# A change to a kernel

A Trainium2 kernel in raw Bass. Each change is traced through the code before it is run; then its result is given, and at the end why.

## The inputs

From the reference program:

~~~python
kernel_name = 'mk_early_fusion_d1_tok_img1024_r4_a06761'
~~~

The reference program's inputs, by name, type and shape:

~~~text
x: float32 [16, 3, 96, 96]
txt: float32 [16, 77, 256]
L0_tok_ln1_g: float32 [768]
L0_tok_ln1_b: float32 [768]
L0_tok_W_proj: float32 [768, 256]
L0_tok_b_proj: float32 [256]
L0_tok_ln2_g: float32 [256]
L0_tok_ln2_b: float32 [256]
L0_tok_cls_token: float32 [1, 1, 256]
L0_tok_pos_emb: float32 [1, 37, 256]
L0_attn_w_attn: float32 [768, 256]
L0_attn_w_proj: float32 [256, 256]
L0_ffn_gate_w: float32 [256, 8]
L0_ffn_w1: float32 [8, 256, 1024]
L0_ffn_b1: float32 [8, 1024]
L0_ffn_w2: float32 [8, 1024, 256]
L0_ffn_b2: float32 [8, 256]
~~~

## The kernel

This version passes the check below. Parts that the changes do not touch are left out, as marked.

~~~python
from contextlib import ExitStack
import concourse.bass as bass
from concourse import mybir
ALU = mybir.AluOpType
ACT = mybir.ActivationFunctionType
AX = mybir.AxisListType
F32 = mybir.dt.float32
BF16 = mybir.dt.bfloat16
F32R = mybir.dt.float32r
I32 = mybir.dt.int32
U32 = mybir.dt.uint32
LN_EPS = 1e-5
MASKED = -1e30
def loop_by(unroll, eng, count, step):
    rest = count % unroll
    for n in range(unroll + rest):
        step(n, n % unroll)
    with eng.Fori(1, count // unroll) as i:
        for n in range(rest, rest + unroll):
            step(unroll * i + n, n % unroll)
def fusion_program(nc, x, txt, ln1_g, ln1_b, w_patch, b_patch, ln2_g, ln2_b, cls_token, pos_emb,
                   w_attn, w_proj, gate_w, w1, b1, w2, b2, out):
    B, C, HH, _ = x.shape
    S, E = txt.shape[1:]
    PS = 16
    G = HH // PS
    T = 1 + G * G + S
    R = B * G
    PD = C * PS * PS
    PC = PD // 128
    EC = E // 128
    H, DK = 16, E // 16
    X, _, F = w1.shape
    FC = F // 128
    SLOT = 128
    NBLK = (B * T + X * (SLOT - 1)) // SLOT
    NBLK += NBLK % 2
    NFULL = -(-B * T // SLOT)
    RES = E
    NOBODY = 1 << 20
    RING = 4
    PIECES = 3
    HG = 4
    NG = H // HG
    PAIRS = 4
    HALF = B // 2
    TILES = G
    WP = G // 2
    PROJ, LOGITS = EC * T, EC * T + E
    token_rows = nc.dram_tensor("token_rows", [B * T, 2 * E], F32)
    patch_rows = nc.dram_tensor("patch_rows", [G, R, E], F32)
    out_rows = out.rearrange("b t d -> (b t) d")
    with ExitStack() as ctx:
        def sb(name, shape, dt=F32):
            return ctx.enter_context(nc.sbuf_tensor(name, shape, dt))
        def sem(name):
            return ctx.enter_context(nc.semaphore(name))
# ... lines 58 to 64 left out
        def carver(room):
            taken = [0]
            def carve(width):
                taken[0] += width
                assert taken[0] <= room.shape[1]
                return room[:, taken[0] - width:taken[0]]
            return carve
# ... lines 72 to 88 left out
        WORK = 5120
        work = sb("work", [128, WORK])
        carve = carver(work[:, :])
        xn = carve(2 * E).rearrange("p (s n) -> p s n", s=2)[0:T]
        xnT = carve(2 * EC * T).rearrange("p (s k t) -> p s k t", s=2, k=EC)
        v_pad = carve(2 * H * 2 * DK).rearrange("p (s g u d) -> p s g u d", s=2, g=H // 2, u=4)[0:T]
        q_sb = carve(EC * T).rearrange("p (c t) -> p c t", c=EC)
# ... lines 96 to 122 left out
        before = sb("before", [T, T], BF16)
# ... lines 124 to 178 left out
        bank = [ctx.enter_context(nc.psum_tensor(f"bank{i}", [128, 512], F32)) for i in range(8)]
# ... lines 180 to 225 left out
        xn_ready = sem("xn_ready")
        xnT_ps = sem("xnT_ps")
        xnT_copied = sem("xnT_copied")
        qk_ps = sem("qk_ps")
        q_copied = sem("q_copied")
        k_copied = sem("k_copied")
        v_ps = sem("v_ps")
        v_copied = sem("v_copied")
# ... lines 234 to 240 left out
        pv_ps = sem("pv_ps")
        rsum_done = sem("rsum_done")
        o_done = sem("o_done")
        proj_ps = sem("proj_ps")
# ... lines 245 to 285 left out
        PATCH_LOADS = 16 * (PC // C)
        Z_LOADS = 16 * 5
        ROW_LOADS = 16 * 2 * WP
        def attention_steps(eng, step):
            for s in range(PEELED):
                step(s, s % 2)
            with eng.Fori(2, B // 2 - 1) as i:
                step(2 * i, 0)
                step(2 * i + 1, 1)
            for s in range(B - 2, B + 2):
                step(s, s % 2)
        def tag(eng, first, last):
            shape = [T, B, last - first, NBLK]
            return eng.tensor_tensor(tagged[:, :, first:last, :], in_blk[:, :, :].unsqueeze(2).to_broadcast(shape),
                                     tags[:, :, first:last].unsqueeze(3).to_broadcast(shape), ALU.mult)
        def entry(n):
            return n if not isinstance(n, int) or 0 <= n < B else None
        def early(index, least):
            return isinstance(index, int) and index < least
# ... lines 305 to 327 left out
            def store_tile(t):
                sp.wait_ge(pz_done, t + 1)
                sp.dma_start(patch_rows[t], pz[:, t, :]).then_inc(st_patch[t % 2], 16)
            def place_tile(t):
                a, u = t // WP, t % WP
                sp.wait_ge(st_patch[t % 2], 16 * (t // 2 + 1))
                for v in range(2):
                    w = 1 + 2 * u + v
                    sp.dma_start(rows[w:w + G * (G - 1) + 1:G, a * HALF:(a + 1) * HALF, :],
                                 patch_rows[t, v * half:(v + 1) * half, :].rearrange("(b h) e -> h b e", h=G))\
                      .then_inc(ld_rows[a], 16)
# ... lines 339 to 349 left out
            def keep(b, par):
                sp.wait_ge(x2n_ready, b + 1)
                sp.dma_start(token_rows[bass.ds(b * T, T), :], x2[:, par, :]).then_inc(st_x2[par], 16)
# ... lines 353 to 360 left out
                if k >= RING:
                    sp.wait_ge(hid_ps, 2 * (k - RING + 1))
                sp.dma_start(w1_now[:, k % RING], w1[bass.ds(e, 1)].rearrange("e (k p) f -> p (e k) f", p=128))\
                    .then_inc(ld_w1[k % RING], 16)
        @block.gpsimd
        def _(pool):
            pool.memset(ident[:, :], 0.0).then_inc(pool_chain, 1)
            pool.memset(ident_bf[:, :], 0.0).then_inc(pool_chain, 1)
            pool.memset(mask_bf[:, :, :], 0.0).then_inc(pool_chain, 1)
            pool.memset(before[:, :], 1.0).then_inc(pool_chain, 1)
            pool.memset(ones_bf[:, :], 1.0).then_inc(pool_const, 1)
            pool.memset(chosen_bf[:, :, :], 0.0)
            pool.memset(ones_f[:, :], 1.0).then_inc(pool_const, 1)
            pool.memset(v_pad[:, :, :, :, :], 0.0).then_inc(v_zero, 1)
            pool.memset(ones_pair[:, :, :], 0.0).then_inc(v_zero, 1)
            pool.memset(minus_half[:, :], -0.5)
            pool.memset(eps[:, :], LN_EPS).then_inc(pool_const, 1)
            pool.memset(head_of[:, :], 1.0).then_inc(pool_chain, 1)
            pool.wait_ge(pool_chain, 5)
            pool.affine_select(out=ident[:, :], in_=ident[:, :], compare_op=ALU.not_equal, fill=1.0,
                               base=0, pattern=[[-1, 128]], channel_multiplier=1).then_inc(pool_const, 1)
            pool.affine_select(out=ident_bf[:, :], in_=ident_bf[:, :], compare_op=ALU.not_equal, fill=1.0,
                               base=0, pattern=[[-1, T]], channel_multiplier=1).then_inc(pool_const, 1)
            pool.affine_select(out=mask_bf[:, :, :], in_=mask_bf[:, :, :], compare_op=ALU.is_ge, fill=MASKED,
                               base=0, pattern=[[0, HG], [-1, T]], channel_multiplier=1).then_inc(pool_const, 1)
            pool.affine_select(out=before[:, :], in_=before[:, :], compare_op=ALU.is_gt, fill=0.0,
                               base=0, pattern=[[1, T]], channel_multiplier=-1).then_inc(pool_const, 1)
            pool.affine_select(out=head_of[:, :], in_=head_of[:, :], compare_op=ALU.is_ge, fill=0.0,
                               base=0, pattern=[[-DK, H // EC]], channel_multiplier=1).then_inc(pool_chain, 1)
            pool.wait_ge(pool_chain, 6)
            pool.affine_select(out=head_of[:, :], in_=head_of[:, :], compare_op=ALU.is_ge, fill=0.0,
                               base=DK - 1, pattern=[[DK, H // EC]], channel_multiplier=-1).then_inc(pool_const, 1)
            pool.iota(expert_no[:, :], pattern=[[1, X]], base=0, channel_multiplier=0,
                      allow_small_or_imprecise_dtypes=True).then_inc(pool_const, 1)
            pool.iota(filled[:, :], pattern=[[SLOT, NFULL]], base=0, channel_multiplier=0,
                      allow_small_or_imprecise_dtypes=True).then_inc(pool_const, 1)
            pool.iota(blk_no[:, :], pattern=[[1, NBLK]], base=0, channel_multiplier=0,
                      allow_small_or_imprecise_dtypes=True).then_inc(pool_const, 1)
            pool.iota(slot_no[:, :], pattern=[[1, SLOT]], base=0, channel_multiplier=0,
                      allow_small_or_imprecise_dtypes=True).then_inc(pool_const, 1)
            pool.iota(tags[:, :, 0], pattern=[[1, B]], base=1, channel_multiplier=0,
                      allow_small_or_imprecise_dtypes=True).then_inc(pool_const, 1)
            pool.iota(tags[:, :, 1], pattern=[[0, B]], base=0, channel_multiplier=1,
                      allow_small_or_imprecise_dtypes=True).then_inc(pool_const, 1)
            def rstd(mv, rs, chain, base):
                n, m, _ = mv.shape
                pool.tensor_tensor(rs[:, :, 1], mv[:, :, 1], eps[0:n, 0:m], ALU.add).then_inc(chain, 1)
                pool.wait_ge(chain, base + 1)
                return pool.tensor_tensor(rs[:, :, 0], rs[:, :, 1], minus_half[0:n, 0:m], ALU.pow)
            def patch_rstd(w):
                pool.wait_ge(px_stats, w + 1)
                rstd(pmv[:, w:w + 1, :], prs[:, w:w + 1, :], px_pool, w).then_inc(px_rstd, 1)
            def tile_rstd(t):
                pool.wait_ge(pz_stats, t + 1)
                rstd(zmv[:, t:t + 1, :], zrs[:, t:t + 1, :], pz_pool, t).then_inc(pz_rstd, 1)
            def add_ln2_b(u):
                pool.tensor_tensor(pos_bc[:, u, :], pos_bc[:, u, :], ln2_b_bc, ALU.add).then_inc(posb_done, 1)
            for w in range(G - 1):
                patch_rstd(w)
            pool.wait_ge(v_zero, 2)
            for v in range(2):
                ins = pool.memset(ones_pair[:, v, v * DK:(v + 1) * DK], 1.0)
            ins.then_inc(v_ones, 1)
            pool.wait_ge(ld_z, Z_LOADS)
            add_ln2_b(0)
            tile_rstd(0)
            patch_rstd(G - 1)
            add_ln2_b(1)
            add_ln2_b(2)
            for t in range(1, TILES - 2):
                tile_rstd(t)
            def ln1_rstd(n):
                g = slice(LN1_GROUPS[n].start, LN1_GROUPS[n].stop)
                pool.wait_ge(ln1_stats, n + 1)
                rstd(mv1[:, g, :], rs1[:, g, :], ln1_pool, 2 * n).then_inc(ln1_pool, 1)
                pool.wait_ge(ln1_pool, 2 * n + 2)
            def normalise(n, par):
                pool.tensor_tensor(xn[:, par, :], rows[:, n, :],
                                   mv1[:, n, 0:1].to_broadcast([T, E]), ALU.subtract).then_inc(xn_scaled, 1)
                pool.wait_ge(xn_scaled, n - 1)
                pool.tensor_tensor(xn[:, par, :], xn[:, par, :],
                                   rs1[:, n, 0:1].to_broadcast([T, E]), ALU.mult).then_inc(xn_ready, 1)
            for n in range(LN1_EARLY):
                ln1_rstd(n)
                tile_rstd(TILES - 2 + n)
            pool.wait_ge(xn_ready, LN1_EARLY)
            def attention(s, par):
                ahead, b = entry(s + 2), entry(s - 1)
                if ahead is not None:
                    pool.wait_ge(xnT_ps, s + 1)
                    normalise(ahead, par)
                if isinstance(s, int) and s + LN1_EARLY < len(LN1_GROUPS):
                    ln1_rstd(s + LN1_EARLY)
                if b is not None:
                    pool.wait_ge(ln2_stats, b + 1)
                    rstd(mv2[:, 1 - par:2 - par, :], rs2[:, 1 - par:2 - par, :], ln2_pool, b).then_inc(ln2_rstd, 1)
            attention_steps(pool, attention)
            last_row = pool.to_reg(B * T - 1)
            def load_block(k):
                if k >= RING:
                    pool.wait_ge(blk_done, k - RING + 1)
                pool.indirect_dma_start(
                    out=blk_in[:, k % RING, :], out_offset=None, in_=token_rows[:, :],
                    in_offset=bass.IndirectOffsetOnAxis(ap=from_row[:, k:k + 1].bitcast(U32), axis=0))\
                    .then_inc(ld_blk[k % RING], 16)
            def store_block(k):
                pool.wait_ge(blk_done, k + 1)
                pool.indirect_dma_start(
                    out=out_rows, out_offset=bass.IndirectOffsetOnAxis(ap=to_row[:, k:k + 1].bitcast(U32), axis=0),
                    in_=blk_out[:, k % 2, :], in_offset=None,
                    bounds_check=last_row, oob_is_err=False).then_inc(st_out[k % 2], 16)
            pool.wait_ge(in_blk_done, 1)
            tag(pool, 0, 2).then_inc(tokens_tagged, 1)
            for par in range(2):
                pool.wait_ge(st_x2[par], 8 * B)
            pool.wait_ge(from_row_done, 1)
            for k in range(RING):
                load_block(k)
            pool.wait_ge(to_row_done, 1)
            for k in range(NBLK):
                if k + RING < NBLK:
                    load_block(k + RING)
                store_block(k)
            for par in range(2):
                pool.wait_ge(st_out[par], 16 * (NBLK // 2))
        @block.scalar
        def _(act):
            for n, vec in enumerate((ln1_g, ln1_b)):
                act.dma_start(ln_rows[2 * n:2 * n + 2, :], vec.rearrange("(u n) -> u n", u=PC // C)).then_inc(ld_ln, 16)
            for u in range(PC // C):
                act.dma_start(w_patch_sb.rearrange("k (c u) e -> k u c e", c=C)[:, u],
                              w_patch.rearrange("(u k c) e -> u k c e", u=PC // C, c=C)[u]).then_inc(ld_patch, 16)
            act.wait_ge(pool_const, 3)
            act.activation(unused[:, :], eps[0:1, 0:1], ACT.Identity)
            act.wait_ge(pg_ready, 1)
            def patch_evict(w):
                par = w % 2
                act.wait_ge(px_T, w + 1)
                for c in range(PC):
                    src = bank[2 * par + c // 3][:, (c % 3) * R:(c % 3 + 1) * R]
                    ins = act.activation(pxT[:, c, w // 2, :, w % 2, :], src.rearrange("p (a r) -> p a r", a=2),
                                         ACT.Identity, bias=pg[:, c // 2, 1, c % 2:c % 2 + 1],
                                         scale=pg[:, c // 2, 0, c % 2:c % 2 + 1])
                ins.then_inc(px_Tcopied, 1)
            for w in range(G):
                patch_evict(w)
            def keep_wT(g):
                act.wait_ge(wT_ps, g + 1)
                dst = w_attnT[:, :, g * 256:(g + 1) * 256] if g < 3 else w_projT[:, :, :]
                act.activation(dst, bank[6 + g % 2][:, :].rearrange("p (k n) -> p k n", k=EC), ACT.Copy)\
                   .then_inc(wT_copied, 1)
            for g in range(4):
                keep_wT(g)
            act.wait_ge(wT_ps, 5)
            act.activation(b1T[:, :], bank[6][:, 0:X * FC], ACT.Copy).then_inc(wT_copied, 1)
            act.wait_ge(v_ones, 1)
            act.wait_ge(pairs_known, 1)
            A, V, OX = bank[0], bank[1], bank[7]
            def copy_xnT(n, par):
                act.wait_ge(xnT_ps, n + 1)
                if not early(n, 2):
                    act.wait_ge(v_ps, n - 1)
                act.activation(xnT[:, par, :, :], OX[:, 0:EC * T].rearrange("p (k t) -> p k t", k=EC),
                               ACT.Copy).then_inc(xnT_copied, 1)
            def copy_q(n):
                act.wait_ge(qk_ps, n + 1)
                if not early(n, 1):
                    act.wait_ge(scores_ps, NG * n)
                act.activation(q_sb, A[:, 0:EC * T].rearrange("p (c t) -> p c t", c=EC), ACT.Copy)\
                   .then_inc(q_copied, 1)
            def copy_k(n, v):
                act.activation(k_pair[:, :, v, :], A[:, EC * T:2 * EC * T].rearrange("p (c t) -> p c t", c=EC),
                               ACT.Identity, scale=in_pair[:, v:v + 1]).then_inc(k_copied, 1)
            def copy_v(n, par):
                act.wait_ge(v_ps, n + 1)
                if not early(n, 2):
                    act.wait_ge(pv_ps, n - 1)
                act.activation(v_pad[:, par, :, 0:4:3, :],
                               V[0:T, 0:E].rearrange("p (g v d) -> p g v d", g=H // 2, v=2), ACT.Copy)\
                   .then_inc(v_copied, 1)
            copy_xnT(0, 0)
            copy_q(0)
            copy_k(0, 0)
            copy_k(0, 1)
            copy_v(0, 0)
            copy_xnT(1, 1)
            def attention(s, par):
                f, n, m, r = entry(s), entry(s + 1), entry(s + 2), entry(s - 2)
                def copy_pT(g):
                    act.wait_ge(pT_ps, NG * f + g + 1)
                    if g == 0 and not early(f, 1):
                        act.wait_ge(pv_ps, f)
                    act.activation(probsT[:, g, :, :, :],
                                   bank[2 + g][0:T, 0:HG * T].rearrange("p (c v t) -> p c v t", c=EC, v=2),
                                   ACT.Copy).then_inc(pT_copied, 1)
                def exponentiate(g):
                    act.wait_ge(shifted, NG * f + g + 1)
                    act.activation(probs[:, g, :, :], probs[:, g, :, :], ACT.Exp, scale=float(DK) ** -0.5)\
                       .then_inc(exp_done, 1)
                if r is not None:
                    act.wait_ge(x2T_ps, r + 1)
                    if not early(r, 1):
                        act.wait_ge(logit_ps, r)
                    act.activation(x2T[:, :, :], A[:, 0:EC * T].rearrange("p (k t) -> p k t", k=EC),
                                   ACT.Copy).then_inc(x2T_copied, 1)
                if f is not None:
                    exponentiate(0)
                    exponentiate(1)
                    copy_pT(0)
                    exponentiate(2)
                    copy_pT(1)
                    exponentiate(3)
                    copy_pT(2)
                if m is not None:
                    copy_xnT(m, par)
                if f is not None:
                    copy_pT(3)
                if n is not None:
                    copy_q(n)
                    copy_k(n, 0)
                    copy_k(n, 1)
                    copy_v(n, 1 - par)
            attention_steps(act, attention)
            for n, part in enumerate((slice(0, B - 1), slice(B - 1, B))):
                act.wait_ge(l_shifted, n + 1)
                act.activation(lexp[:, part, :], lexp[:, part, :], ACT.Exp).then_inc(l_exp, 1)
            act.activation(unused[:, :], ones_f[0:1, 0:1], ACT.Gelu)
            act.wait_ge(blk_ex_done, 1)
            def upper_w2(k, e):
                for c in range(0, FC, FC // 2):
                    part = slice(c, c + FC // 2)
                    act.activation(w2_up[:, part, :], w2_sb[:, bass.ds(e, 1), part, :], ACT.Copy)\
                       .then_inc(w2_upper, 1)
            def expert(k, par, last=False):
                e = act.value_load(blk_ex[0:1, bass.ds(k, 1)], min_val=0, max_val=X - 1)
                if early(k, 1):
                    upper_w2(k, e)
                for c in range(FC):
                    if c % 4 == 0:
                        act.wait_ge(hid_ps, 2 * k + c // 4 + 1)
                        if not early(k, 2):
                            act.wait_ge(act_split, k - 1)
                    ins = act.activation(actT[:, par, c, :],
                                         bank[2 * par + c // 4][:, c % 4 * 128:(c % 4 + 1) * 128],
                                         ACT.Gelu, bias=b1T[:, bass.ds(e * FC + c, 1)])
                    if c % 4 == 3:
                        ins.then_inc(gelu_done, 1)
                if not early(k, 1) and not last:
                    act.wait_ge(y_ps, k)
                    upper_w2(k, e)
            for e in range(X):
                act.wait_ge(ld_w2[e], 16)
            loop_by(2, act, NBLK - 1, expert)
            expert(NBLK - 1, 1, last=True)
        @block.tensor
        def _(pe):
            pe.wait_ge(pool_const, 7)
            def patch_T(w):
                par = w % 2
                pe.wait_ge(px_norm, w + 1)
                if w >= 2:
                    pe.wait_ge(px_Tcopied, w - 1)
                for c in range(PC):
                    ins = pe.transpose(bank[2 * par + c // 3][:, (c % 3) * R:(c % 3 + 1) * R],
                                       pxn[:, par, c * 128:(c + 1) * 128], ident[0:R, 0:R])
                ins.then_inc(px_T, 1)
            def patch_mm(t):
                a, u = t // WP, t % WP
                pe.wait_ge(px_Tcopied, 2 * u + 2)
                if t >= 2:
                    pe.wait_ge(pz_biased, t - 1)
                for c in range(PC):
                    ins = pe.matmul(bank[4 + t % 2][0:R, 0:E],
                                    pxT[:, c, u, a, :, :].rearrange("p v r -> p (v r)"), w_patch_sb[:, c, :],
                                    start=(c == 0), stop=(c == PC - 1))
                ins.then_inc(pz_ps, 1)
            def weight_T(g):
                if g == 0:
                    pe.wait_ge(ld_nat, 32)
                if g >= 2:
                    pe.wait_ge(wT_copied, g - 1)
                for k in range(EC):
                    for i in range(2):
                        ins = pe.transpose(bank[6 + g % 2][:, k * 256 + i * 128:k * 256 + (i + 1) * 128],
                                           w_nat[:, 2 * g + i, k * 128:(k + 1) * 128], ident[:, :])
                ins.then_inc(wT_ps, 1)
            pe.wait_ge(ld_ln, 32)
            for c in range(C):
                ins = pe.transpose(bank[7][:, 4 * c:4 * c + 4], ln_rows.rearrange("r (k c) -> r c k", c=C)[:, c, :],
                                   ident[0:4, 0:4])
            ins.then_inc(pg_ps, 1)
            patch_T(0)
            patch_T(1)
            patch_T(2)
            pe.wait_ge(ld_patch, PATCH_LOADS)
            patch_mm(0)
            patch_T(3)
            patch_T(4)
            patch_mm(1)
            patch_T(5)
            patch_mm(2)
            pe.wait_ge(pg_ready, 1)
            weight_T(0)
            patch_mm(3)
            weight_T(1)
            patch_mm(4)
            weight_T(2)
            weight_T(3)
            pe.wait_ge(wT_copied, 3)
            pe.wait_ge(ld_const, 32)
            pe.transpose(bank[6][:, 0:X * FC], b1_nat[:, :], ident[0:X * FC, 0:X * FC]).then_inc(wT_ps, 1)
            patch_mm(5)
            pe.wait_ge(wT_copied, 5)
            A, V, O, OX = bank[0], bank[1], bank[6], bank[7]
            def norm_T(n, par):
                pe.wait_ge(xn_ready, n + 1)
                for k in range(EC):
                    ins = pe.transpose(OX[:, k * T:(k + 1) * T], xn[:, par, k * 128:(k + 1) * 128],
                                       ident[0:T, 0:T])
                ins.then_inc(xnT_ps, 1)
            def project_qk(n, par):
                pe.wait_ge(xnT_copied, n + 1)
                for m in range(2 * EC):
                    for k in range(EC):
                        ins = pe.matmul(A[:, m * T:(m + 1) * T], w_attnT[:, k, m * 128:(m + 1) * 128],
                                        xnT[:, par, k, :], start=(k == 0), stop=(k == EC - 1))
                ins.then_inc(qk_ps, 1)
            def project_v(n, par):
                for k in range(EC):
                    ins = pe.matmul(V[0:T, 0:E], xnT[:, par, k, :], w_attnT[:, k, 2 * E:3 * E],
                                    start=(k == 0), stop=(k == EC - 1))
                ins.then_inc(v_ps, 1)
            def mask(g):
                pe.matmul(bank[2 + g][0:T, 0:HG * T], ident_bf[:, :],
                          mask_bf[:, :, :].rearrange("p h t -> p (h t)"), start=True, stop=False)
            picks = chosen_bf[:, :, :].rearrange("p b x -> p (b x)")
            def early_ranks():
                pe.wait_ge(chosen_done, 1)
                pe.wait_ge(pT_copied, NG * B)
                pe.matmul(bank[4][0:T, 0:B * X], before[:, :], picks, start=True, stop=False)
                for d in range(1, B):
                    pe.matmul(bank[4][0:T, d * X:B * X], ones_bf[:, :], picks[:, 0:(B - d) * X],
                              start=False, stop=False)
                pe.matmul(bank[5][0:T, 0:B * X], ones_bf[:, :], picks, start=True, stop=False)\
                  .then_inc(early_ranks_ps, 1)
            norm_T(0, 0)
            pe.wait_ge(px_Tcopied, G)
            project_qk(0, 0)
            project_v(0, 0)
            norm_T(1, 1)
            pe.wait_ge(pz_biased, TILES)
            for g in range(NG):
                mask(g)
            pe.wait_ge(v_ones, 1)
            def attention(s, par):
                f, n, m, b, r = entry(s), entry(s + 1), entry(s + 2), entry(s - 1), entry(s - 2)
                def probs_T(g):
                    pe.wait_ge(exp_done, NG * f + g + 1)
                    for i in range(HG):
                        ins = pe.transpose(bank[2 + g][0:T, i * T:(i + 1) * T], probs[:, g, i, :], ident[0:T, 0:T])
                    ins.then_inc(pT_ps, 1)
                def next_mask(g):
                    pe.wait_ge(pT_copied, NG * f + g + 1)
                    mask(g)
                if r is not None:
                    if f is not None:
                        pe.wait_ge(k_copied, 2 * f + 2)
                    pe.wait_ge(x2n_ready, r + 1)
                    for k in range(EC):
                        ins = pe.transpose(A[:, k * T:(k + 1) * T], x2[:, par, k * 128:(k + 1) * 128],
                                           ident[0:T, 0:T])
                    ins.then_inc(x2T_ps, 1)
                if f is not None:
                    pe.wait_ge(q_copied, f + 1)
                    pe.wait_ge(k_copied, 2 * f + 2)
                    for c in range(EC):
                        for j in range(PAIRS):
                            rows_j = slice(32 * j, 32 * j + 32)
                            ins = pe.matmul(bank[2 + j][0:T, c * 2 * T:(c + 1) * 2 * T], q_sb[rows_j, c, :],
                                            k_pair[rows_j, c, :, :].rearrange("p v t -> p (v t)"),
                                            start=False, stop=(c == EC - 1))
                            if c == EC - 1:
                                ins.then_inc(scores_ps, 1)
                if r is not None:
                    pe.wait_ge(x2T_copied, r + 1)
                    if b is not None:
                        pe.wait_ge(o_done, b + 1)
                    for k in range(EC):
                        ins = pe.matmul(O[0:T, LOGITS:LOGITS + X], x2T[:, k, :], gate_sb[:, k, :],
                                        start=(k == 0), stop=(k == EC - 1))
                    ins.then_inc(logit_ps, 1)
                if b is not None:
                    pe.wait_ge(o_done, b + 1)
                    if f is None:
                        pe.wait_ge(logit_kept, r + 1)
                    for k in range(EC):
                        ins = pe.matmul(O[0:T, PROJ:PROJ + E], oT[:, k, :], w_projT[:, k, :],
                                        start=(k == 0), stop=(k == EC - 1))
                    ins.then_inc(proj_ps, 1)
                if n is not None:
                    project_qk(n, 1 - par)
                    if f is not None:
                        pe.wait_ge(v_copied, f + 1)
                    project_v(n, 1 - par)
                if f is not None:
                    probs_T(0)
                if f is not None:
                    probs_T(1)
                if m is not None:
                    pe.wait_ge(xnT_copied, s + 2)
                    if b is not None:
                        pe.wait_ge(rsum_done, b + 1)
                    norm_T(m, par)
                if f is not None:
                    probs_T(2)
                    probs_T(3)
                    if n is not None:
                        for g in range(NG - 1):
                            next_mask(g)
                    pe.wait_ge(pT_copied, NG * (f + 1))
                    if b is not None:
                        pe.wait_ge(resid_done, b + 1)
                    if r is not None:
                        pe.wait_ge(logit_kept, r + 1)
                    pe.wait_ge(v_copied, f + 1)
                    if m is not None:
                        pe.wait_ge(xnT_copied, m + 1)
                    for v in range(2):
                        for j in range(PAIRS):
                            out = OX[32 * j:32 * j + 32, EC * T:2 * EC * T]
                            ins = pe.matmul(out, ones_pair[:, v, :], probsT[:, j, :, v, :],
                                            start=(v == 0), stop=(v == 1), skip_group_check=True)
                    ins.then_inc(sums_ps, 1)
                    for c in range(EC):
                        for v in range(2):
                            for j in range(PAIRS):
                                out = O[32 * j:32 * j + 32, c * T:(c + 1) * T]
                                ins = pe.matmul(out, v_pad[:, par, PAIRS * c + j, 2 * v:2 * v + 2, :]
                                                .rearrange("p u d -> p (u d)"), probsT[:, j, c, v, :],
                                                start=(c == 0 and v == 0), stop=(v == 1), skip_group_check=True)
                    ins.then_inc(pv_ps, 1)
                    if n is not None:
                        next_mask(NG - 1)
                if b is not None and f is None:
                    early_ranks()
            attention_steps(pe, attention)
            pe.wait_ge(chosen_done, 2)
            last = slice((B - 1) * X, B * X)
            pe.matmul(bank[4][0:T, last], before[:, :], picks[:, last], start=False, stop=True)
            pe.matmul(bank[5][0:T, last], ones_bf[:, :], picks[:, last], start=False, stop=True).then_inc(rank_ps, 1)
            def tell(out, first, last):
                for b in range(B):
                    if first == 0 and b % (B // 2) == 0:
                        pe.wait_ge(in_slot_done, 2 * b // B + 1)
                    ins = pe.matmul(out, in_slot[:, b, :], tagged[:, b, first:last, :].rearrange("p f k -> p (f k)"),
                                    start=(b == 0), stop=(b == B - 1))
                return ins
            pe.wait_ge(tokens_tagged, 1)
            tell(bank[2][:, 0:2 * NBLK], 0, 2).then_inc(tokens_ps, 1)
            pe.wait_ge(weights_tagged, 1)
            tell(bank[7][:, 0:PIECES * NBLK], 2, 2 + PIECES).then_inc(weights_ps, 1)
            pe.wait_ge(blk_ex_done, 1)
            def block_T(k, slot):
                pe.wait_ge(ld_blk[slot], 16 // RING * (k - slot) + 16)
                if not early(k, 1):
                    pe.wait_ge(blkT_copied, k)
                for c in range(EC):
                    ins = pe.transpose(bank[6][:, c * 128:(c + 1) * 128],
                                       blk_in[:, slot, c * 128:(c + 1) * 128], ident[:, :])
                ins.then_inc(blkT_ps, 1)
            def hidden(k, slot):
                par = slot % 2
                pe.wait_ge(blkT_copied, k + 1)
                pe.wait_ge(ld_w1[slot], 16 // RING * (k - slot) + 16)
                for n in range(FC // 4):
                    if not early(k, 2):
                        pe.wait_ge(gelu_done, 2 * (k - 2) + n + 1)
                    for j in range(4):
                        f = 4 * n + j
                        for c in range(EC):
                            ins = pe.matmul(bank[2 * par + n][:, j * 128:(j + 1) * 128],
                                            w1_now[:, slot, c, f * 128:(f + 1) * 128], blkT[:, par, c, :],
                                            start=(c == 0), stop=(c == EC - 1))
                    ins.then_inc(hid_ps, 1)
            def down(k, par):
                pe.wait_ge(act_split, k + 1)
                if not early(k, 2):
                    pe.wait_ge(y_biased, k - 1)
                for c in range(FC):
                    if c % (FC // 2) == 0:
                        pe.wait_ge(w2_split, 2 * k + c // (FC // 2) + 1)
                    for n, (a, w) in enumerate(((act_up, w2_up), (act_up, w2_low), (act_low, w2_up))):
                        ins = pe.matmul(bank[4 + par][:, 0:E], a[:, c, :], w[:, c, :],
                                        start=(c == 0 and n == 0), stop=(c == FC - 1 and n == 2))
                ins.then_inc(y_ps, 1)
            def down_whole(k, par):
                pe.wait_ge(w2_copied, 1)
                pe.wait_ge(y_biased, k - 1)
                for c in range(FC):
                    if c % 4 == 0:
                        pe.wait_ge(gelu_done, 2 * k + c // 4 + 1)
                    ins = pe.matmul(bank[4 + par][:, 0:E], actT[:, par, c, :], w2_last[:, c, :],
                                    start=(c == 0), stop=(c == FC - 1))
                ins.then_inc(y_ps, 1)
            def turn(k, slot, more=True):
                par = slot % 2
                hidden(k + 1, (slot + 1) % RING)
                if more:
                    block_T(k + 2, (slot + 2) % RING)
                down(k, par)
            block_T(0, 0)
            block_T(1, 1)
            hidden(0, 0)
            loop_by(RING, pe, NBLK - 2, turn)
            turn(NBLK - 2, 0, more=False)
            down_whole(NBLK - 1, 1)
        @block.vector
        def _(dve):
            patches = px.rearrange("r c (p w q) -> r c w p q", p=PS, w=G)
            def patch_stats(w):
                for c in range(C):
                    if w == 0:
                        dve.wait_ge(ld_x[c], 16)
                    ins = dve.bn_stats(px_six[:, w, c, :], patches[:, c, w])
                ins.then_inc(p_chain, 1)
                dve.wait_ge(p_chain, w + 1)
                dve.bn_aggr(pmv[:, w, :], px_six[:, w, :, :]).then_inc(px_stats, 1)
            def patch_norm(w):
                dve.wait_ge(px_rstd, w + 1)
                if w >= 2:
                    dve.wait_ge(px_T, w - 1)
                dve.tensor_scalar(pxn[:, w % 2, :].rearrange("r (c p q) -> r c p q", c=C, p=PS),
                                  patches[:, :, w], pmv[:, w, 0:1], prs[:, w, 0:1],
                                  ALU.subtract, ALU.mult).then_inc(px_norm, 1)
            def tile_stats(t):
                z = pz[:, t, :]
                dve.wait_ge(pz_ps, t + 1)
                dve.tensor_tensor(z, bank[4 + t % 2][0:R, 0:E], b_patch_bc, ALU.add).then_inc(pz_biased, 1)
                dve.wait_ge(pz_biased, t + 1)
                dve.bn_stats(pz_six[:, t, :], z).then_inc(pz_chain, 1)
                dve.wait_ge(pz_chain, t + 1)
                dve.bn_aggr(zmv[:, t, :], pz_six[:, t, :]).then_inc(pz_stats, 1)
                dve.wait_ge(pz_stats, t + 1)
                dve.scalar_tensor_tensor(out=z, in0=z, scalar=zmv[:, t, 0:1], in1=ln2_g_bc,
                                         op0=ALU.subtract, op1=ALU.mult).then_inc(pz_scaled, 1)
            def tile_rows(t):
                z = pz[:, t, :]
                if t < WP:
                    dve.wait_ge(posb_done, t + 1)
                dve.wait_ge(pz_scaled, t + 1)
                dve.wait_ge(pz_rstd, t + 1)
                dve.scalar_tensor_tensor(out=z, in0=z, scalar=zrs[:, t, 0:1], in1=pos_bc[:, t % WP, :],
                                         op0=ALU.mult, op1=ALU.add).then_inc(pz_done, 1)
            dve.wait_ge(pool_const, 8)
            dve.tensor_reduce(in_pair[:, :], head_of[:, :].rearrange("p (j v) -> p v j", v=2), AX.X, ALU.add)\
               .then_inc(pairs_known, 1)
            dve.wait_ge(pg_ps, 1)
            dve.tensor_copy(pg[:, :, :, :].rearrange("p c n u -> p (c n u)"), bank[7][:, 0:4 * C]).then_inc(pg_ready, 1)
            patch_stats(0)
            patch_stats(1)
            for w in range(G - 2):
                patch_norm(w)
                patch_stats(w + 2)
            dve.wait_ge(ld_z, Z_LOADS)
            tile_stats(0)
            patch_norm(G - 2)
            tile_rows(0)
            patch_norm(G - 1)
            dve.wait_ge(ld_cls, 32)
            dve.tensor_tensor(cls_pos[:, 0, :], cls_pos[:, 0, :], cls_pos[:, 1, :], ALU.add)\
               .then_inc(cls_done, 1)
            for t in range(1, TILES - 2):
                tile_stats(t)
                tile_rows(t)
            def ln1_statistics(n):
                entries = LN1_GROUPS[n]
                if entries.start <= HALF < entries.stop:
                    dve.wait_ge(ld_rows[1], ROW_LOADS)
                for b in entries:
                    ins = dve.bn_stats(six1[:, b, :], rows[:, b, :])
                ins.then_inc(ln1_chain, 1)
                dve.wait_ge(ln1_chain, n + 1)
                for b in entries:
                    ins = dve.bn_aggr(mv1[:, b, :], six1[:, b, :])
                ins.then_inc(ln1_stats, 1)
            dve.wait_ge(ld_txt, 32)
            dve.wait_ge(ld_rows[0], ROW_LOADS)
            ln1_statistics(0)
            tile_stats(TILES - 2)
            dve.wait_ge(ln1_pool, 2)
            for b in LN1_GROUPS[0]:
                dve.tensor_scalar(xn[:, b, :], rows[:, b, :], mv1[:, b, 0:1], rs1[:, b, 0:1],
                                  ALU.subtract, ALU.mult).then_inc(xn_ready, 1)
            tile_rows(TILES - 2)
# ... lines 955 to 958 left out
            def then(*results):
                for ins in results:
                    ins.then_inc(r_chain, 1)
                steps[0] += len(results)
                dve.wait_ge(r_chain, steps[0])
            def shift_logits(first, last):
                n = last - first
                over_x = lmax[:, first:last].unsqueeze(2).to_broadcast([T, n, X])
                lg, key = logits[:, first:last, :], lkey[:, first:last, :]
                then(dve.tensor_reduce(lmax[:, first:last], lg, AX.X, ALU.max))
                dve.tensor_tensor(lexp[:, first:last, :], lg, over_x, ALU.subtract).then_inc(l_shifted, 1)
                then(dve.tensor_tensor(key, lg, over_x, ALU.is_equal))
            def choose(first, last):
                n = last - first
                key, pick = lkey[:, first:last, :], chosen[:, first:last, :]
                then(dve.scalar_tensor_tensor(out=key, in0=key, scalar=float(-X),
                                              in1=expert_no[:, :].unsqueeze(1).to_broadcast([T, n, X]),
                                              op0=ALU.mult, op1=ALU.add))
                then(dve.tensor_reduce(lfirst[:, first:last], key, AX.X, ALU.min))
                then(dve.tensor_tensor(pick, key, lfirst[:, first:last].unsqueeze(2).to_broadcast([T, n, X]),
                                       ALU.is_equal))
                if first:
                    dve.wait_ge(early_ranks_ps, 1)
                dve.tensor_copy(chosen_bf[:, first:last, :], pick).then_inc(chosen_done, 1)
            dve.wait_ge(pool_const, 14)
            A, V, O, OX = bank[0], bank[1], bank[6], bank[7]
            def attention(s, par):
                f, b, r = entry(s), entry(s - 1), entry(s - 2)
                ending = isinstance(s, int) and s == B
                def keep_logits():
                    dve.wait_ge(logit_ps, r + 1)
                    dve.tensor_copy(logits[:, r, :], O[0:T, LOGITS:LOGITS + X]).then_inc(logit_kept, 1)
                def largest(g):
                    dve.wait_ge(scores_ps, NG * f + g + 1)
                    dve.tensor_reduce(smax[:, g, :], bank[2 + g][0:T, 0:HG * T].rearrange("p (h t) -> p h t", h=HG),
                                      AX.X, ALU.max).then_inc(max_done, 1)
                def subtract_largest(g):
                    dve.wait_ge(max_done, NG * f + g + 1)
                    if g == 0 and not early(f, 1):
                        dve.wait_ge(pT_ps, NG * f)
                    dve.tensor_tensor(probs[:, g, :, :],
                                      bank[2 + g][0:T, 0:HG * T].rearrange("p (h t) -> p h t", h=HG),
                                      smax[:, g, :].unsqueeze(2).to_broadcast([T, HG, T]),
                                      ALU.subtract).then_inc(shifted, 1)
                if b is not None:
                    dve.wait_ge(sums_ps, b + 1)
                    dve.reciprocal(rsum, OX[:, EC * T:2 * EC * T]).then_inc(rsum_done, 1)
                    dve.wait_ge(pv_ps, b + 1)
                    dve.wait_ge(rsum_done, b + 1)
                    if not early(b, 1):
                        dve.wait_ge(proj_ps, b)
# ... lines 1010 to 1049 left out
            def weight_piece(n):
                return dve.tensor_copy(tags[:, :, 2 + n], weight[:, :])
            def rest_of_weight(n):
                return dve.tensor_tensor(weight[:, :], weight[:, :], tags[:, :, 2 + n], ALU.subtract)
# ... lines 1054 to 1105 left out
            def copy_block(k, par):
                dve.wait_ge(blkT_ps, k + 1)
                if not early(k, 2):
                    dve.wait_ge(hid_ps, 2 * (k - 1))
                dve.tensor_copy(blkT[:, par, :, :], bank[6][:, 0:E].rearrange("p (c t) -> p c t", c=EC))\
                   .then_inc(blkT_copied, 1)
            def expert_of(k, known):
                base, off = k
                if off not in known:
                    known[off] = dve.value_load(blk_ex[0:1, bass.ds(base + off, 1)], min_val=0, max_val=X - 1)
                return known[off]
            def split_act(k, par):
                dve.wait_ge(gelu_done, 2 * k + 2)
                if not early(k, 1):
                    dve.wait_ge(y_ps, k)
                dve.tensor_copy(act_up[:, :, :], actT[:, par]).then_inc(act_upper, 1)
                dve.wait_ge(act_upper, k + 1)
                dve.tensor_tensor(act_low[:, :, :], actT[:, par], act_up[:, :, :].bitcast(F32), ALU.subtract)\
                   .then_inc(act_split, 1)
            def lower_w2(k, half, e):
                part = slice(half * FC // 2, (half + 1) * FC // 2)
                dve.wait_ge(w2_upper, 2 * k + half + 1)
                dve.tensor_tensor(w2_low[:, part, :], w2_sb[:, bass.ds(e, 1), part, :],
                                  w2_up[:, part, :].bitcast(F32), ALU.subtract).then_inc(w2_split, 1)
            def finish_block(k, slot, e):
                par = slot % 2
                y = blk_out[:, par, :]
                dve.wait_ge(y_ps, k + 1)
                if not early(k, 2):
                    dve.wait_ge(st_out[par], 8 * (k - par))
                dve.tensor_tensor(y, bank[4 + par][:, 0:E], b2_bc[:, e, :], ALU.add).then_inc(y_biased, 1)
                dve.wait_ge(y_biased, k + 1)
                dve.wait_ge(ld_blk[slot], 16 // RING * (k - slot) + 16)
                dve.scalar_tensor_tensor(out=y, in0=y, scalar=slot_weight[:, bass.ds(k, 1)],
                                         in1=blk_in[:, slot, RES:RES + E], op0=ALU.mult, op1=ALU.add)\
                   .then_inc(blk_done, 1)
            def turn(base, off, slot, known):
                k = base + off
                split_act(k, slot % 2)
                for half in range(2):
                    lower_w2(k, half, expert_of((base, off), known))
                copy_block(k + 2, slot % 2)
                finish_block(k - 1, (slot - 1) % RING, expert_of((base, off - 1), known))
# ... lines 1149 to 1177 left out
_INS = ["x", "txt", "L0_tok_ln1_g", "L0_tok_ln1_b", "L0_tok_W_proj", "L0_tok_b_proj", "L0_tok_ln2_g",
        "L0_tok_ln2_b", "L0_tok_cls_token", "L0_tok_pos_emb", "L0_attn_w_attn", "L0_attn_w_proj",
        "L0_ffn_gate_w", "L0_ffn_w1", "L0_ffn_b1", "L0_ffn_w2", "L0_ffn_b2"]
def kernel(**inputs):
# ... lines 1182 to 1187 left out
    for name in _INS:
        a = _np.ascontiguousarray(inputs[name])
        arrays[f"in_{name}_dram"] = a
        args.append(nc.dram_tensor(f"in_{name}_dram", a.shape, _mybir.dt.from_np(a.dtype),
# ... lines 1192 to 1195 left out
    args.append(nc.dram_tensor("out_0_dram", shape, _mybir.dt.float32, kind="ExternalOutput").ap())
# ... lines 1197 to 1200 left out
~~~

## The check

Each version is built for the chip and then run in the instruction-level simulator with its race detector on. The run must end, and the outputs must be finite and agree with the reference within bounds. A version can fail by a data race, a semaphore race, a deadlock, NaN or inf, wrong values, a read of memory that it has not written, or a refusal by the build. The simulator fills memory that was never written with NaN and refuses most reads of bytes that still belong to an earlier tile.

## Change 1, to the kernel above

~~~diff
--- before.py
+++ after.py
@@ -520,7 +520,7 @@
                 act.wait_ge(xnT_ps, n + 1)
                 if not early(n, 2):
                     act.wait_ge(v_ps, n - 1)
-                act.activation(xnT[:, par, :, :], OX[:, 0:EC * T].rearrange("p (k t) -> p k t", k=EC),
+                act.activation(xnT[:, par, :, :], V[:, E:E + EC * T].rearrange("p (k t) -> p k t", k=EC),
                                ACT.Copy).then_inc(xnT_copied, 1)
             def copy_q(n):
                 act.wait_ge(qk_ps, n + 1)
@@ -571,15 +571,14 @@
                     copy_pT(1)
                     exponentiate(3)
                     copy_pT(2)
-                if m is not None:
-                    copy_xnT(m, par)
-                if f is not None:
                     copy_pT(3)
                 if n is not None:
                     copy_q(n)
                     copy_k(n, 0)
                     copy_k(n, 1)
                     copy_v(n, 1 - par)
+                if m is not None:
+                    copy_xnT(m, par)
             attention_steps(act, attention)
             for n, part in enumerate((slice(0, B - 1), slice(B - 1, B))):
                 act.wait_ge(l_shifted, n + 1)
@@ -675,7 +674,7 @@
             def norm_T(n, par):
                 pe.wait_ge(xn_ready, n + 1)
                 for k in range(EC):
-                    ins = pe.transpose(OX[:, k * T:(k + 1) * T], xn[:, par, k * 128:(k + 1) * 128],
+                    ins = pe.transpose(V[:, E + k * T:E + (k + 1) * T], xn[:, par, k * 128:(k + 1) * 128],
                                        ident[0:T, 0:T])
                 ins.then_inc(xnT_ps, 1)
             def project_qk(n, par):
@@ -759,19 +758,17 @@
                     ins.then_inc(proj_ps, 1)
                 if n is not None:
                     project_qk(n, 1 - par)
+                if f is not None:
+                    probs_T(0)
+                if n is not None:
                     if f is not None:
                         pe.wait_ge(v_copied, f + 1)
+                    pe.wait_ge(xnT_copied, n + 1)
                     project_v(n, 1 - par)
-                if f is not None:
-                    probs_T(0)
+                if m is not None:
+                    norm_T(m, par)
                 if f is not None:
                     probs_T(1)
-                if m is not None:
-                    pe.wait_ge(xnT_copied, s + 2)
-                    if b is not None:
-                        pe.wait_ge(rsum_done, b + 1)
-                    norm_T(m, par)
-                if f is not None:
                     probs_T(2)
                     probs_T(3)
                     if n is not None:
@@ -783,8 +780,8 @@
                     if r is not None:
                         pe.wait_ge(logit_kept, r + 1)
                     pe.wait_ge(v_copied, f + 1)
-                    if m is not None:
-                        pe.wait_ge(xnT_copied, m + 1)
+                    if b is not None:
+                        pe.wait_ge(rsum_done, b + 1)
                     for v in range(2):
                         for j in range(PAIRS):
                             out = OX[32 * j:32 * j + 32, EC * T:2 * EC * T]
~~~

### Trace

1. Hunks in order.
 - `copy_xnT` (ACT) reads `V[:, E:E+EC*T]` (bank 1) instead of `OX[:, 0:EC*T]` (bank 7).
 - ACT's `attention` moves `copy_xnT(m, par)` from before `copy_pT(3)` to the end, after `copy_v(n)`.
 - `norm_T` (PE) writes bank 1, columns E onward.
 - PE's `attention` puts `probs_T(0)` before `project_v`, adds `xnT_copied >= n+1`, and moves `norm_T(m)` directly after `project_v(n)`. The waits `xnT_copied >= s+2` and `rsum_done >= b+1` before `norm_T` go.
 - Before the `OX` sums, `xnT_copied >= m+1` is replaced by `rsum_done >= b+1`.

2. Does the new range fit? `w_attnT[..., g*256:...]` for g<3 gives E=256 and EC=2. Bank 6 holds `LOGITS + X = 2T+256+X` columns within 512, so V's `256+2T` also fits. PE writes PSUM and ACT reads it, both legal.

3. Does sharing bank 1 break accumulation? `project_v` issues k=0 with start and k=1 with stop back to back, and no transpose falls between them. A start clears written bits, not data, so the waiting xnT columns survive. PE matmuls and transposes complete in program order. Values hold.

4. What used bank 1 before? `patch_T(4)` wrote banks 0 and 1, and ACT's `patch_evict(4)` reads them. `norm_T(0,0)` stands before `pe.wait_ge(px_Tcopied, G)`. However, `patch_mm(5)` has u=2 and already waits `px_Tcopied >= 6`, with six patch columns in all. That wait closes the question.

5. Middle trip, s=4: f=4, n=5, m=6. PE waits `v_copied >= 5` and `xnT_copied >= 6`, runs `project_v(5)`, then `norm_T(6)`. Could ACT's `copy_v(5)` read bank 1 during `norm_T(6)`? ACT reaches it only after `copy_pT(3)`, which waits `pT_ps >= 20`. PE reaches 20 in `probs_T(3)`, after `norm_T(6)`. The read is therefore ordered behind the write. ACT then runs `copy_xnT(6)`, and the next trip's `project_v(6)` waits `v_copied >= 6` and `xnT_copied >= 7`. The loop is ordered.

6. First trip, s=0: f=0, n=1, m=2. `project_v(1)` waits `v_copied >= 1` and `xnT_copied >= 2`; `norm_T(2)` follows, and `copy_v(1)` comes after `pT_ps >= 4`. Last trips: s=B-2 has no m, and s=B-1 has no n. Both are covered by the same waits.

7. The prologue has no probabilities chain. PE runs `norm_T(0,0)`, `project_qk(0,0)` (waits `xnT_copied >= 1`), `project_v(0,0)` (`v_ps`=1), then `norm_T(1,1)`, whose only wait is `xn_ready >= 2`. ACT runs `copy_xnT(0,0)`, `copy_q(0)`, two `copy_k`, then `copy_v(0,0)`, which waits `v_ps >= 1` and reads `V[0:T, 0:E]`. Is `norm_T(1,1)` after `copy_v(0,0)`? No `v_copied` wait precedes it, and the first stands in `attention(0)`. Is `copy_v(0,0)` after `norm_T(1,1)`? `xnT_ps >= 2` is waited on only in the following `copy_xnT(1,1)`. `xn_ready` is raised by DVE after LN1 statistics, independently of `copy_v`. Neither direction is ordered.

8. Columns differ, 0:256 against 256 onward, but bank and quadrants are the same. The Trainium skill's PSUM page says a TensorE write and a ScalarE read on one bank and quadrant collide even at disjoint columns, and that the guard belongs on bank × quadrant. Previously `norm_T(1,1)` wrote bank 7, already drained by `copy_xnT(0,0)`, so this overlap is new.

9. Does `OX` still hold its order? DVE's `reciprocal(rsum, OX...)` for b is covered by the moved `rsum_done >= b+1` before the next sums. The dropped `xnT_copied` wait is unneeded there, since xnT left that bank.

10. Deadlock? For m=2, `norm_T` needs `xn_ready >= 3`; Pool's `normalise(2)` needs `xnT_ps >= 1`, met early. ACT's late `copy_xnT(m)` waits `v_ps >= m-1`, already posted, and is needed only by the next trip's `project_qk`. `copy_q(n)` needs `scores_ps >= NG*n`, posted earlier in the trip. No cycle appears. The xnT slot written for m was last read by `project_v(m-2)`, which the same wait covers.

11. DVE's `attention` is partly left out; its visible reads of `OX` suffice for step 9. The one fault found is the unordered bank 1 pair in the prologue, `norm_T(1,1)` against `copy_v(0,0)`. Values would probably agree in a simulator that keeps columns apart, but the conflict check should meet this pair first. The forecast is a data race by PSUM bank conflict.

Verdict before the run: it fails with a data race (chance of passing: 17 in 100).

### Result

The version failed with a data race.

~~~text
PsumBankConflict: PSUM bank conflict (core 0): Activation READ(bank1) and the earlier PE WRITE(bank1) both use PSUM bank 1, partitions 0-31, and nothing orders them: the earlier instruction is PE instruction #106 and engine Activation is only synchronized with PE instructions through #104.
Prior Instruction I-1856 :  PE Matmult out=[dt.float32@bank1_set+370:[[512, 128], [1, 114]]] in=[dt.float32@ident_set:[[128, 114], [1, 114]], dt.float32@work_set+384:[[5120, 114], [1, 128]]] start_tensor_calc=True stop_tensor_calc=True is_transpose=True tile_size=(128, 128) tile_position=(0, 0)  update:S[xnT_ps]++1
Current Instruction I-907 : ACT Activation wait:S[v_ps]>=1 out=[dt.float32@work_set+968:[[5120, 114], [64, 8], [48, 2], [1, 16]]] in=[dt.float32@bank1_set:[[512, 114], [1, 256]], 0, 1, 0] func=ActivationFunctionType.Copy  update:S[v_copied]++1
~~~

## Trying a fix

Steps 7 and 8 already found this. PE #106 is the k=1 transpose of `norm_T(1, 1)`, at bank 1 column 370 = E + T. The ACT read of 256 columns is `copy_v(0, 0)`, whose `v_ps` wait covers PE only through #104, the last matmul of `project_v(0, 0)`.

~~~diff
--- before.py
+++ after.py
@@ -707,4 +707,5 @@
             project_qk(0, 0)
             project_v(0, 0)
+            pe.wait_ge(v_copied, 1)
             norm_T(1, 1)
             pe.wait_ge(pz_biased, TILES)
~~~

`norm_T(1, 1)` now starts after `copy_v(0, 0)` has read bank 1. That copy needs only `v_ps >= 1`, `v_ones` and earlier copies, none of which depends on the delayed transpose, so no cycle forms and no count changes. The loop places already order both directions through `v_copied`, `xnT_copied` and `pT_ps`. What remains is a second conflict in the loop or in left-out lines that this early failure hid. Chance of passing: 88 in 100.

The patched version passed the check.

The run confirms that the added `pe.wait_ge(v_copied, 1)` closes the prologue pair, and the check found no second fault behind it; the patched version was not run on a chip. The patch cures the fault and gives up the overlap of `norm_T(1, 1)` with `copy_v(0, 0)` and with the ACT copies before it. The rest of change 1 stays. The forecast's "needs only `v_ps >= 1`, `v_ones` and earlier copies" is false: ACT also passes `act.wait_ge(pairs_known, 1)`, which does not depend on the transpose either.

## Why change 1 failed

The rule, from the skill's PSUM page and the message: two engines on one bank and quadrant need an order, even at disjoint columns. In the kernel before the change `norm_T` wrote bank 7, and `project_qk` had waited for `copy_xnT(0, 0)` to empty it. By that page an overlap on the chip raises `PSUM_COLLISION` and can return wrong data, so a chip would be harmed whenever the two coincide (not run).

The trace in hindsight. The forecast before the run was right. Step 7 decided it, with step 8 giving the rule.

Two side claims are false. Step 7: "waited on only in the following `copy_xnT(1,1)`"; Pool's `pool.wait_ge(xnT_ps, s + 1)` also asks for 2 at s=1, which does not order ACT's copy. Step 10: "needed only by the next trip's `project_qk`"; the added `pe.wait_ge(xnT_copied, n + 1)` makes the next trip's `project_v` ask for it too, as step 5 had said.

The loop argument in step 5 recounts correctly: `pT_ps` >= 20 follows `norm_T(6)`. The patched version keeps the moved `rsum_done` wait of step 9 and the late `copy_xnT(m)` of step 10, so the check met no fault there. Step 11 declared the left-out lines of DVE's `attention` and took its visible reads of `OX` as enough.

To carry over. When a PE output moves into a PSUM bank that another engine drains, check the unrolled prologue as well as the loop. Each drain and each PE write that share a quadrant of that bank need an order, in either direction, whatever columns they use. One wait or a chain of waits can give it.
